# A change to a kernel

A Trainium2 kernel in raw Bass. Each change is traced through the code before it is run; then its result is given, and at the end why.

## The inputs

From the reference program:

~~~python
kernel_name = 'mk_gnn_ffn_d1_gnn_r8_7d7b9e'
_drawn_inputs = setup_inputs
def setup_inputs(seed: int=0):
    np.random.seed(seed)
    _w = jnp.asarray
    def _rec_inputs():
        import jax
        import jax.numpy as jnp
        _gk = jax.random.key(seed)
        x = -6.415e-05 + 1 * jax.random.normal(jax.random.fold_in(_gk, 1), (2500, 512), jnp.float32)
        src = jax.random.randint(jax.random.fold_in(_gk, 2), (80000,), 0, 2500, jnp.int32)
        dst = jnp.minimum((2500 * jax.random.uniform(jax.random.fold_in(_gk, 3), (80000,)) ** 2.0).astype(jnp.int32), 19999)
        _o = jnp.argsort(dst, stable=True)
        src = src[_o]
        dst = dst[_o]
        edge_type_8 = jax.random.randint(jax.random.fold_in(_gk, 12), (80000,), 0, 8, jnp.int32)
        return (x, src, dst, edge_type_8)
    x, src, dst, edge_type_8 = _rec_inputs()
    def _L0_gnn_setup():
        import jax, jax.numpy as jnp
        import numpy as np
        N = 2500
        E = 20000
        D = 512
        R = 8
        key = jax.random.key(seed)
        ks = jax.random.split(key, 8)
        inp = {'input': jax.random.normal(ks[0], (N, D), dtype=jnp.float32), 'heads': jax.random.randint(ks[1], (E,), 0, N), 'tails': jax.random.randint(ks[2], (E,), 0, N), 'rel': jax.random.randint(ks[3], (E,), 0, R), 'W_self': jax.random.normal(ks[4], (D, D), dtype=jnp.float32) * 0.03, 'b_self': jnp.zeros((D,), dtype=jnp.float32), 'W_rel': jax.random.normal(ks[5], (2 * R, D, D), dtype=jnp.float32) * 0.03, 'b_rel': jnp.zeros((2 * R, D), dtype=jnp.float32)}
        return inp
    _L0_gnn_all = _L0_gnn_setup()
    _L0_gnn_in = {k: v for k, v in _L0_gnn_all.items() if k in ('W_self', 'b_self', 'W_rel', 'b_rel')}
    del _L0_gnn_all
    def _L0_ffn_setup():
        import jax, jax.numpy as jnp
        import numpy as np
        BINS = jnp.array([-1.5, -1.0, -0.5, 0.0, 0.5, 1.0, 1.5], dtype=jnp.float32)
        N_BINS = BINS.shape[0] + 1
        INDEX = 0
        key = jax.random.key(seed)
        k1, k2 = jax.random.split(key)
        x = jax.random.normal(k1, (8, 512, 512), dtype=jnp.float32)
        W = jax.random.normal(k2, (N_BINS, 512, 512), dtype=jnp.float32) * 0.02
        return {'x': x, 'W': W}
    _L0_ffn_all = _L0_ffn_setup()
    _L0_ffn_in = {k: v for k, v in _L0_ffn_all.items() if k in ('W',)}
    del _L0_ffn_all
    return {'x': x, 'src': src, 'dst': dst, 'edge_type_8': edge_type_8, 'L0_gnn_W_self': _L0_gnn_in['W_self'], 'L0_gnn_b_self': _L0_gnn_in['b_self'], 'L0_gnn_W_rel': _L0_gnn_in['W_rel'], 'L0_gnn_b_rel': _L0_gnn_in['b_rel'], 'L0_ffn_W': _L0_ffn_in['W']}
def setup_inputs(seed=0):
    import zlib
    import numpy as np
    out = dict(_drawn_inputs(seed))
    spreads = {'L0_gnn_b_self': (0.0, 0.34), 'L0_gnn_b_rel': (0.0, 0.1)}
    factors = {}
    for name, (base, spread) in spreads.items():
        noise = np.random.default_rng([zlib.crc32(name.encode()), seed]).standard_normal(out[name].shape)
        drawn = base * np.exp(spread * noise) if base else spread * noise
        out[name] = jnp.asarray(drawn.astype(out[name].dtype))
    for name, factor in factors.items():
        out[name] = (out[name] * factor).astype(out[name].dtype)
    return out
~~~

## The kernel

This version passes the check below. Parts that the changes do not touch are left out, as marked.

~~~python
import concourse.bass as bass
from concourse import mybir
from contextlib import ExitStack
F32 = mybir.dt.float32
F16 = mybir.dt.float16
I32 = mybir.dt.int32
ALU = mybir.AluOpType
ACT = mybir.ActivationFunctionType
AX_X = mybir.AxisListType.X
P = 128
N = 2500
D = 512
DK = D // P
NT = -(-N // P)
NPAD = NT * P
LAST = N - (NT - 1) * P
R = 8
NW = 2 * R + 1
SELF = NW - 1
E = 80000
# ... lines 21 to 36 stand in the diff
VROWS = R * NPAD
K_BINS = 8
FT = 28
BINS = [-1.5, -1.0, -0.5, 0.0, 0.5, 1.0, 1.5]
# ... lines 41 to 43 left out
assert EC * P == E and STEPS * ITS == NT and LIT * LT == LTD and LIT < R * ITS
for blocks in BLOCKS:
    assert sum(w for _, _, w in blocks) == LTD and blocks[-1][0] + blocks[-1][1] >= EC
    assert all((min(c0 + n, EC) - c0) * P + NT * (GT * P - 1) < (w + GT) * P for c0, n, w in blocks)
for d, c0, n0, its, cols, win in PERMS:
    end = c0 + its * sum(cols)
    assert end in (BLOCKS[d][1][0], PERMS[4][1]) or EC <= end <= ECP
def perm_step(perm, n, u):
    at = PERMS.index(perm)
    return sum(its * len(cols) for _, _, _, its, cols, _ in PERMS[:at]) + len(perm[4]) * (n - perm[2]) + u
# ... lines 54 to 56 left out
CHUNK_A = LT // 2
PER_STEP = [range(0, 4), range(4, 8), range(8, 12), range(12, 18)]
def build(nc, x, src, dst, etype, w_self, b_self, w_rel, b_rel, w_ffn, out):
    ctx = ExitStack()
    with ctx:
        def sb(name, shape, dt):
            return ctx.enter_context(nc.sbuf_tensor(name, shape, dt))
        def sem(name):
            return ctx.enter_context(nc.semaphore(name))
        table = [nc.dram_tensor(f"table{d}", (VROWS, 2 * D), F16) for d in range(2)]
        rows = nc.dram_tensor("ffn_rows", (NPAD, 2 * D), I32)
# ... lines 68 to 73 left out
        acc = sb("acc", [P, NT * D], F32)
        gath = sb("gath", [P, LT * 2 * D], F16)
# ... lines 76 to 78 left out
        ea = [gf[:, e0 + ECP * i:e0 + ECP * (i + 1)] for i in range(5)]
        e_src, e_dst, e_type = (a.bitcast(I32) for a in ea[0:3])
        e_bin, e_pos = ea[3], ea[4]
        e_tmp = [gf[:, ECP * i:ECP * (i + 1)].bitcast(I32) for i in range(2)]
        b0 = e0 + 5 * ECP
# ... lines 84 to 88 left out
        xin = gath[:, 8192:12288].bitcast(F32).rearrange("p (s n) -> p s n", s=4)
        ftmp = gath[:, 12288:16384].bitcast(F32).rearrange("p (s n) -> p s n", s=4)
        trow = sb("trow", [P, 4, 2 * D], F16)
# ... lines 92 to 94 left out
        code_hi0, code_lo0 = sb("code_hi0", [P, ECP], F32), sb("code_lo0", [P, ECP], F32)
        c1 = 28672
        e_hi = [code_hi0[:, :], big[:, c1:c1 + 2 * ECP].bitcast(F32)]
        e_lo = [code_lo0[:, :], big[:, c1 + 2 * ECP:c1 + 4 * ECP].bitcast(F32)]
        e_row = [big[:, c:c + ECP] for c in (32768, c1 + 4 * ECP)]
# ... lines 100 to 105 left out
        loc = sb("loc", [P, 2 * LTD + 4], F16)
# ... lines 107 to 119 left out
        before = sb("before", [P, P], F32)
# ... lines 121 to 126 left out
        ex = sb("ex", [P, 12], I32)
        exf = sb("exf", [P, 12, K_BINS], I32)
        ssf = sb("ssf", [P, K_BINS], F32)
        st = sb("st", [P, NT, 6], F32)
        mv = sb("mv", [P, NT, 2], F32)
        ln = sb("ln", [P, 6, NT], F32)
# ... lines 133 to 139 left out
        fgi = sb("fgi", [P, FT], I32)
        fsi = sb("fsi", [P, FT], I32)
        fbin = sb("fbin", [1, FT], I32)
# ... lines 143 to 145 left out
        bank = [ctx.enter_context(nc.psum_tensor(f"bank{i}", [P, D], F32)) for i in range(8)]
        pj = bank[0:2]
# ... lines 148 to 150 left out
        ld_x = [sem(f"ld_x{i}") for i in range(ITS)]
# ... lines 152 to 156 left out
        ld_x2 = [sem(f"ld_x2{i}") for i in range(4)]
# ... lines 158 to 179 left out
        code_used = sem("code_used")
# ... lines 181 to 185 left out
        acc_zero = sem("acc_zero")
        got = [sem(f"got{i}") for i in range(LT)]
        idx_copied = sem("idx_copied")
        wf_sq = sem("wf_sq")
# ... lines 190 to 196 stand in the diff
        f_x1 = sem("f_x1")
        f_code = sem("f_code")
        f_used = sem("f_used")
        f_perm = sem("f_perm")
# ... lines 201 to 209 left out
        def w_dram(w):
            return w_self if w == SELF else w_rel[w]
        @block.sync
        def _(sp):
            xg = x[0:(NT - 1) * P, :].rearrange("(t p) d -> p t d", p=P)
            accv = acc[:, :].rearrange("p (t d) -> p t d", t=NT)
            sp.wait_ge(pads, 1)
            for tile, edges in ((e_src, src), (e_dst, dst), (e_type, etype)):
                sp.dma_start(tile[:, 0:EC], edges.rearrange("(p f) -> p f", p=P)).then_inc(ld_edges, 16)
            for g in range(ITS):
                hi = min(STEPS * (g + 1), NT - 1)
                sp.dma_start(accv[:, STEPS * g:hi, :], xg[:, STEPS * g:hi, :]).then_inc(ld_x[g], 16)
            sp.wait_ge(pads, 2)
            sp.dma_start(accv[0:LAST, NT - 1, :], x[(NT - 1) * P:N, :]).then_inc(ld_x[ITS - 1], 16)
            for i, w in enumerate(w_order):
                if i >= 4:
                    sp.wait_ge(squares, i - 3)
                sp.dma_start(wraw[(i + 2) % 4].rearrange("p (c d) -> p c d", c=DK),
                             w_dram(w).rearrange("(c p) d -> p c d", p=P)).then_inc(ld_sq[(i + 2) % 4], 16)
                if i == 3:
                    sp.wait_ge(pads, 3)
                    for row in (0, 32):
                        sp.dma_start(braw[row + SELF:row + NW, :],
                                     b_self.rearrange("(a d) -> a d", a=1)).then_inc(ld_b, 16)
                        sp.dma_start(braw[row:row + SELF, :], b_rel).then_inc(ld_b, 16)
            def w_chunk(w, q, own=None):
                sp.wait_ge(wt_mm, 4 * w + q + 4)
# ... lines 237 to 239 left out
                sp.dma_start(wstage[:, :, :], source).then_inc(ld_wc, 16)
            def store_rows(w, q, u, d, r):
                sp.wait_ge(proj_read, NT * w + STEPS * q + u + 3)
                sp.dma_start(table[d].ap()[bass.ds((r * NT + STEPS * q + u) * P, P), :],
                             trow[:, u, :]).then_inc(row_out[u], 16)
            def relation(w, d, own=None):
                with sp.Fori(0, DK) as q:
# ... lines 247 to 251 left out
            with sp.Fori(0, R) as w:
                relation(w, 0)
            with sp.Fori(R, 2 * R - 1) as w:
                relation(w, 1)
            relation(2 * R - 1, 1, w_self)
            for k in range(K_BINS):
                if k == 0:
                    sp.wait_ge(proj_read, NT * NW + 2)
                else:
                    sp.wait_ge(wf_lo, k)
                sp.dma_start(wfraw.rearrange("p (c o) -> p c o", c=DK),
                             w_ffn[k].rearrange("(c p) o -> p c o", p=P)).then_inc(ld_wf, 16)
            sp.wait_ge(agg, 2 * LTD + LT)
            def load_x(j, u, n=P):
                sp.dma_start(xin[0:n, u, :], x[bass.ds(j * P, n), :]).then_inc(ld_x2[u], 16)
            for u in range(STEPS):
                load_x(u, u)
            with sp.Fori(1, ITS - 1) as i:
                for u in range(STEPS):
                    sp.wait_ge(x1_done, STEPS * i + u - STEPS + 1)
                    load_x(STEPS * i + u, u)
            for u in range(STEPS):
# ... lines 274 to 286 stand in the diff
            nc.gpsimd.iota(dif[:, :], pattern=[[1, P]], base=0, channel_multiplier=-1)
            nc.gpsimd.iota(difw[:, :], pattern=[[1, NW]], base=0, channel_multiplier=-1)
            nc.gpsimd.iota(node1[:, :], pattern=[[P, NT]], base=1, channel_multiplier=1).then_inc(consts_i, 1)
            pool.wait_ge(y_ready, NT)
            nc.gpsimd.memset(acc[:, :], 0.0).then_inc(acc_zero, 1)
            def gather_set(i, d, which):
                v0, v1 = (0, CHUNK_A) if which == 0 else (CHUNK_A, LT)
                pool.wait_ge(agg, LT * i + v1)
                nc.gpsimd.tensor_copy(gidr[:, v0:v1], gidx[:, bass.ds(LT * i + v0, v1 - v0)]).then_inc(idx_copied, 1)
                pool.wait_ge(idx_copied, 2 * i + which + 1)
                pool.nop(nofuse=True)
# ... lines 298 to 301 left out
            for d in range(2):
                pool.wait_ge(lists, 2 * d + 1)
                for u in range(4):
                    pool.wait_ge(row_out[u], 16 * (1 + R * ITS * (d + 1)))
                begin, full = LIT * d, BLOCKS[d][0][2] // LT
                with pool.Fori(begin, begin + full) as i:
                    for which in range(2):
                        gather_set(i, d, which)
                pool.wait_ge(lists, 2 * d + 2)
# ... lines 311 to 316 stand in the diff
            pool.wait_ge(f_x1, 16 * NT)
            def fetch(t):
                pool.indirect_dma_start(out=frow[:, t % 4, :].bitcast(I32), out_offset=None, in_=rows.ap(),
                                        in_offset=bass.IndirectOffsetOnAxis(ap=fgi[:, t:t + 1], axis=0)
# ... lines 321 to 335 left out
        def _(act):
            nc.scalar.sem_inc(agg_read, 3)
            nc.scalar.sem_inc(f_yT, 2)
            for i, w in enumerate(w_order):
# ... lines 340 to 344 left out
                nc.scalar.activation(trow[:, 0:2, :].rearrange("p s n -> p (s n)"), wraw[(i + 2) % 4], ACT.Square,
                                     accum_out=ssq[:, w:w + 1]).then_inc(squares, 1)
                if i == 5:
                    act.wait_ge(root, 1)
                    nc.scalar.activation(ln[:, 1, :], ln[:, 0, :], ACT.Sqrt).then_inc(root, 1)
                if i == 10:
                    with act.Fori(0, NT // 2) as j:
                        for u in range(2):
                            act.wait_ge(yt_mm, 2 * j + u + 1)
                            nc.scalar.copy(yT[:, 0, :, bass.ds((2 * j + u) * P, P)],
                                           pj[u][:, :].rearrange("p (k n) -> p k n", k=DK)).then_inc(yt_hi, 1)
            act.wait_ge(ld_b, 64)
            nc.scalar.activation(trow[0:NW, 2, 0:D], braw[0:NW, :], ACT.Square, scale=1.0 / 32,
                                 accum_out=ssq[0:NW, NW:NW + 1]).then_inc(squares, 1)
            def w_high(buf, c, q):
                act.wait_ge(wt_mm, c + 1)
                nc.scalar.activation(wmov[:, buf, 0, q, :] if isinstance(q, int) else
                                     wmov[:, buf, 0].rearrange("p k n -> p (k n)")[:, bass.ds(q * D, D)],
                                     wt[:, :], ACT.Copy, scale=ex[:, 3:4].bitcast(F32)).then_inc(wt_hi, 1)
# ... lines 364 to 367 left out
            def row_high(w, q, u):
                act.wait_ge(proj, NT * w + STEPS * q + u + 1)
                act.wait_ge(row_out[u], 16 * (ITS * w + q + 1))
                nc.scalar.activation(trow[:, u, 0:D], pj[u % 2][:, :], ACT.Copy,
                                     scale=2.0 ** -14).then_inc(proj_hi, 1)
            def multiply_codes(n, u, perm):
                d, cols = perm[0], perm[4]
                act.wait_ge(hot_ready, perm_step(perm, n, u) + 1)
                act.nop(nofuse=True)
                for v in range(cols[u]):
                    s = (u % 2) * 5 + v
                    f = perm_column(perm, n, u, v)
                    nc.scalar.activation(ohr[:, s, 1, :], ohr[:, s, 0, :], ACT.Copy, scale=e_lo[d][:, bass.ds(f, 1)])
                    last = nc.scalar.activation(ohr[:, s, 0, :], ohr[:, s, 0, :], ACT.Copy,
                                                scale=e_hi[d][:, bass.ds(f, 1)])
                last.then_inc(code_ready, 1)
            def iteration(w, nxt, q, perm, chunk):
                for u in range(STEPS):
                    row_high(w, q, u)
                    if u == 2 and chunk:
                        w_high(nxt, 4 * (w + 1) + q, q)
                    if perm and u < len(perm[4]):
                        multiply_codes(ITS * (w - 1) + q, u, perm)
            def relation(w, nxt, perm):
                with act.Fori(0, DK) as q:
                    iteration(w, nxt, q, perm, True)
                iteration(w, nxt, DK, perm, False)
            relation(0, 1, None)
            with act.Fori(0, 3) as pair:
                for par in range(2):
                    relation(2 * pair + par + 1, par, PERMS[0])
            relation(7, 0, PERMS[0])
            for perm, first in ((PERMS[1], 8), (PERMS[2], 12)):
                with act.Fori(0, 2) as pair:
                    for par in range(2):
                        relation(2 * pair + par + first, 1 - par, perm)
            for perm in PERMS[3:]:
                with act.Fori(perm[2], perm[2] + perm[3]) as n:
                    for u in range(len(perm[4])):
                        multiply_codes(n, u, perm)
            for u in range(4):
                act.wait_ge(row_out[u], 16 * (1 + 2 * R * ITS))
            for k in range(K_BINS):
# ... lines 411 to 413 left out
                nc.scalar.activation(trow[:, 0:2, :].rearrange("p s n -> p (s n)"), wfraw, ACT.Square,
                                     accum_out=ssf[:, k:k + 1]).then_inc(wf_sq, 1)
                act.wait_ge(small_in, 13 + k)
                nc.scalar.activation(wf[:, 4096 * k:4096 * k + 2048], wfraw, ACT.Copy,
                                     scale=exf[:, 3, k:k + 1].bitcast(F32)).then_inc(wf_hi, 1)
# ... lines 419 to 432 stand in the diff
                    nc.scalar.copy(fyT[:, u % 2, :], pj[u % 2][:, :].bitcast(F16)).then_inc(f_yT, 1)
        @block.tensor
        def _(pe):
            nc.tensor.sem_inc(code_used, 2)
            nc.tensor.sem_inc(agg, LT)
# ... lines 438 to 440 left out
            def offsets(base, n_bins=NT, wins=None, d=0):
                wins = wins or [w // GT for _, _, w in BLOCKS[d]]
# ... lines 443 to 456 left out
            with pe.Fori(0, NT // 4) as i:
                for u in range(4):
                    pe.wait_ge(y_ready, 4 * i + u + 1)
                    pe.wait_ge(yt_lo, 4 * i + u + 1)
                    for k in range(DK):
                        mm = nc.tensor.transpose(pj[u % 2][:, k * P:(k + 1) * P], ytmp[:, u, k * P:(k + 1) * P],
# ... lines 463 to 470 left out
                mm.then_inc(wt_mm, 1)
            pe.wait_ge(ld_sq[(NW - 1 + 2) % 4], 16 * ((NW - 1) // 4 + 1))
            raw0 = wraw[(NW - 1 + 2) % 4]
# ... lines 474 to 484 stand in the diff
                    yh = big[:, bass.ds(k * NPAD + j * P, P)]
                    yl = big[:, bass.ds((DK + k) * NPAD + j * P, P)]
                    nc.tensor.matmul(ps, yh, wmov[:, buf, 0, k, :], start=False, stop=False)
                    nc.tensor.matmul(ps, yh, wmov[:, buf, 1, k, :], start=False, stop=False)
                    mm = nc.tensor.matmul(ps, yl, wmov[:, buf, 0, k, :], start=False, stop=(k == DK - 1))
                mm.then_inc(proj, 1)
            def permute(n, u, perm):
                cols, win = perm[4:6]
                pe.wait_ge(code_ready, perm_step(perm, n, u) + 1)
                for v in range(cols[u]):
                    s = (u % 2) * 5 + v
                    for h in range(2):
                        mm = nc.tensor.matmul(pm[h][:, 0:win], ohr[:, s, h, :], ohc[:, s, 0:win], start=False,
                                              stop=False, skip_group_check=True)
                mm.then_inc(code_used, 1)
# ... lines 500 to 510 left out
            def sum_tiles(i, vs):
                for v in vs:
                    t = LT * i + v
                    ps = ag[v // GT % 3][:, :]
                    if v % GT == 0:
                        pe.wait_ge(oh_ready, t + GT)
                        pe.wait_ge(agg_read, LT // GT * i + v // GT + 1)
                    pe.wait_ge(got[v], 16 * (i + 1))
                    nc.tensor.matmul(ps, oh[:, v, :], gath[:, v * 2 * D:v * 2 * D + D], start=(v % GT == 0),
                                     stop=False)
                    nc.tensor.matmul(ps, oh[:, v, :], gath[:, v * 2 * D + D:(v + 1) * 2 * D], start=False,
# ... lines 522 to 528 stand in the diff
                    if summing is not None:
                        sum_tiles(summing, PER_STEP[u])
                    if perm and u:
                        permute(ITS * (w - 1) + q, u - 1, perm)
            def relation(w, par, perm=None, summing=False, lead=0):
                pe.wait_ge(wt_lo, 4 * (w + 1) + 1)
                pe.nop(nofuse=True)
                at = ITS * (w - R) - 1 if summing else None
                for q in range(lead):
                    iteration(w, par, q, True, perm, None)
                with pe.Fori(lead, DK) as q:
                    iteration(w, par, q, True, perm, at + q if summing else None)
                iteration(w, par, DK, False, perm, at + DK if summing else None)
# ... lines 542 to 544 left out
            with pe.Fori(0, 2) as pair:
                for par in range(2):
                    relation(2 * pair + par + 1, 1 - par, PERMS[0])
            relation(5, 1, PERMS[0])
            offsets(8, d=1)
            for w in range(6, 8):
                relation(w, w % 2, PERMS[0])
            close_block(BLOCKS[0][0][2])
            open_block(1, BLOCKS[0][1][2])
            relation(8, 0, PERMS[1], True, lead=1)
            for w in range(9, 12):
                relation(w, w % 2, PERMS[1], True)
            close_block(BLOCKS[0][1][2])
            open_block(2, BLOCKS[1][0][2])
            with pe.Fori(0, 2) as pair:
                for par in range(2):
                    relation(2 * pair + par + 12, par, PERMS[2], True)
# ... lines 562 to 576 stand in the diff
                        sum_tiles(rest + 2 * k + half, vs)
                    if half == 0:
                        pe.wait_ge(wf_sq, k + 1)
                        pe.wait_ge(small_in, 12 + k)
                        small(pj[0][:, 0:K_BINS], ones[:, :], ssf[:, :]).then_inc(small_out, 1)
            with pe.Fori(rest + 2 * K_BINS, 2 * LIT) as i:
                for vs in PER_STEP:
                    sum_tiles(i, vs)
# ... lines 585 to 589 left out
            def f_transpose(m, slot, uses):
                pe.wait_ge(f_got[slot], 16 * uses)
                pe.wait_ge(f_yT, m + 1)
                for c in range(2 * DK):
                    mm = nc.tensor.transpose(pj[slot % 2][:, :].bitcast(F16)[:, c * P:(c + 1) * P],
                                             frow[:, slot, c * P:(c + 1) * P], ident_h[:, :])
                mm.then_inc(f_tr, 1)
            def f_product(t, slot):
                pe.wait_ge(f_yT, t + 3)
                pe.wait_ge(f_add, t + 1)
                pe.nop(nofuse=True)
                kb = pe.value_load(fbin[0:1, bass.ds(t, 1)], min_val=0, max_val=K_BINS - 1)
                ps = ag[slot % 2][:, :]
                for k in range(DK):
                    wh = wf[:, bass.ds(kb * 4096 + k * D, D)]
                    wl = wf[:, bass.ds(kb * 4096 + 2048 + k * D, D)]
                    yh = fyT[:, slot % 2, k * P:(k + 1) * P]
                    yl = fyT[:, slot % 2, (DK + k) * P:(DK + k + 1) * P]
                    nc.tensor.matmul(ps, yh, wh, start=(k == 0), stop=False)
                    nc.tensor.matmul(ps, yh, wl, start=False, stop=False)
                    mm = nc.tensor.matmul(ps, yl, wh, start=False, stop=(k == DK - 1))
# ... lines 611 to 614 left out
            with pe.Fori(0, FT // 4 - 1) as i:
# ... lines 616 to 624 left out
        def _(dve):
# ... lines 626 to 637 left out
            V.memset(e_src[:, EC:ECP], NPAD)
            V.memset(e_dst[:, EC:ECP], NPAD)
            V.memset(e_type[:, EC:ECP], 0).then_inc(pads, 1)
            V.memset(acc[:, (NT - 1) * D:NT * D], 0.0).then_inc(pads, 1)
            V.memset(ssq[:, :], 0.0)
            V.memset(braw, 0.0).then_inc(pads, 1)
            V.memset(ones[:, :], 1.0)
            V.memset(zeros[:, :], 0.0)
            V.memset(bmov[:, :], 0.0)
            chain(V.memset(ssf[:, :], 0.0))
            dve.wait_ge(consts_i, 1)
            V.tensor_copy(iota_f[:, :], iota_i[:, 0:WIN // GT])
            V.tensor_copy(iota_h[:, :], iota_i[:, :])
            V.tensor_scalar(ident_h[:, :], dif[:, :], 0.0, None, ALU.is_equal)
            V.tensor_scalar(before[:, :], dif[:, :], 0.0, None, ALU.is_gt)
            V.tensor_copy(node1f[:, :], node1[:, :])
            V.tensor_scalar(invalid[:, :], node1[:, :], float(N), -100.0, ALU.is_gt, ALU.mult)
            V.tensor_scalar(selw[:, 0, :], difw[:, :], 0.0, 2.0 ** 13, ALU.is_equal, ALU.mult)
            V.tensor_scalar(selw[:, 1, :], difw[:, :], -32.0, 2.0 ** 13, ALU.is_equal, ALU.mult)
# ... lines 657 to 659 left out
            for w in range(NW):
                last = V.tensor_scalar(sel[:, w, :], ones[:, :], selw[:, 0, w:w + 1], None, ALU.mult)
            chain(last)
            dve.wait_ge(ld_edges, 48)
            def prepare(d):
# ... lines 665 to 668 left out
                chain(V.scalar_tensor_tensor(out=a, in0=e_type, scalar=float(NPAD), in1=other, op0=ALU.mult,
                                             op1=ALU.add))
                chain(V.tensor_scalar(b, a, 11, None, ALU.logical_shift_right))
                chain(V.tensor_scalar(e_pos.bitcast(I32), a, 2047, None, ALU.bitwise_and))
                chain(V.tensor_copy(e_lo[d], e_pos.bitcast(I32)))
                chain(V.tensor_scalar(a, node, P - 1, None, ALU.bitwise_and))
                chain(V.scalar_tensor_tensor(out=e_hi[d], in0=a, scalar=float(VROWS // 2048), in1=b, op0=ALU.mult,
# ... lines 676 to 686 left out
            def rank_bin(m, d, blk, b):
# ... lines 688 to 694 left out
                dve.nop(nofuse=True)
                V.copy_predicated(e_pos[:, cols], ind[:, 0:n].bitcast(I32), scan[:, 0:n]).then_inc(rank, 1)
                dve.wait_ge(rank, m + 3)
            def offsets(out0, bins_out, n_bins, wins, tiles):
# ... lines 699 to 702 left out
                chain(V.tensor_scalar(t, ag[1][0:n_bins, 0:blocks], (group - 1) / 2, 1.0 / group, ALU.add, ALU.mult))
                chain(V.tensor_scalar(t, t, RND, None, ALU.add))
                chain(V.tensor_scalar(t, t, -RND, None, ALU.add))
                for b in range(blocks):
                    cols = slice(b * n_bins, (b + 1) * n_bins)
                    V.tensor_scalar(tbc[0:n_bins, :], ones[0:n_bins, :], tcol[0:n_bins, b:b + 1], None,
                                    ALU.mult).then_inc(small_in, 1)
                    dve.wait_ge(small_out, out0 + 2 + 2 * b)
                    chain(V.scalar_tensor_tensor(out=off[:, cols], in0=ag[0][:, 0:n_bins], scalar=group,
                                                 in1=pre[:, cols], op0=ALU.mult, op1=ALU.add))
# ... lines 713 to 729 left out
            def norm_factors(at):
                V.tensor_scalar(ln[:, 0, :], mv[:, :, 1], 1e-5, None, ALU.add).then_inc(root, 1)
# ... lines 732 to 739 left out
            for g in range(ITS):
                dve.wait_ge(ld_x[g], 32 if g == ITS - 1 else 16)
                for j in range(STEPS * g, STEPS * (g + 1)):
                    last = V.bn_stats(st[:, j, :], acc[:, j * D:(j + 1) * D])
            chain(last)
            for j in range(NT):
                last = V.bn_aggr(mv[:, j, :], st[:, j, :])
            chain(last)
            norm_factors(0)
            def normed(n, u, tile, done):
                V.tensor_scalar(tile[:, u, :], acc[:, bass.ds(n * D, D)], ln[:, 4, bass.ds(n, 1)],
                                ln[:, 5, bass.ds(n, 1)], ALU.add, ALU.mult).then_inc(done, 1)
            def y_low(n, u):
                dve.wait_ge(yt_hi, n + 1)
                V.tensor_tensor(yT[:, 1, :, bass.ds(n * P, P)], pj[u % 2][:, :].rearrange("p (k n) -> p k n", k=DK),
                                yT[:, 0, :, bass.ds(n * P, P)], ALU.subtract).then_inc(yt_lo, 1)
# ... lines 756 to 790 left out
            V.tensor_tensor(bmov[32:64, :], braw[32:64, :], bh[32:64, :], ALU.subtract).then_inc(small_in, 1)
            def w_low(buf, c, q):
                dve.wait_ge(wt_hi, c + 1)
                V.scalar_tensor_tensor(
                    out=wmov[:, buf, 1].rearrange("p k n -> p (k n)")[:, bass.ds(q * D, D)], in0=wt[:, :],
                    scalar=w_scale, in1=wmov[:, buf, 0].rearrange("p k n -> p (k n)")[:, bass.ds(q * D, D)],
                    op0=ALU.mult, op1=ALU.subtract).then_inc(wt_lo, 1)
            for q in range(DK):
                w_low(0, q, q)
            def hot_codes(n, u, perm):
                d, cols, win = perm[0], *perm[4:6]
                back = 2 if len(cols) == 4 else (1, 3, 2)[u]
                dve.wait_ge(code_used, perm_step(perm, n, u) - back + 3)
                for v in range(cols[u]):
                    s = (u % 2) * 5 + v
                    f = perm_column(perm, n, u, v)
                    V.tensor_scalar(ohr[:, s, 0, :], iota_h[:, 0:P], e_row[d][:, bass.ds(f, 1)], None, ALU.is_equal)
                    last = V.tensor_scalar(ohc[:, s, 0:win], iota_h[:, 0:win], e_col[d][:, bass.ds(f, 1)], None,
                                           ALU.is_equal)
                last.then_inc(hot_ready, 1)
            def one_hots(i, vs):
                for v in vs:
                    t = LT * i + v
                    dve.wait_ge(agg, t + 1)
                    V.tensor_scalar(oh[:, v, :], iota_h[:, 0:P], loc[:, bass.ds(t, 1)], None,
                                    ALU.is_equal).then_inc(oh_ready, 1)
            def accumulate(i, vs):
                for v in vs[::GT]:
                    g = LT // GT * i + v // GT
                    j = dve.value_load(lbin[0:1, bass.ds(g, 1)], min_val=0, max_val=NT - 1)
                    tile = acc[:, bass.ds(j * D, D)]
                    dve.wait_ge(agg, LT * i + v + GT + LT)
                    dve.wait_ge(agg_read, g + 3)
                    V.scalar_tensor_tensor(out=tile, in0=ag[v // GT % 3][:, :], scalar=agg_scale, in1=tile,
                                           op0=ALU.mult, op1=ALU.add).then_inc(agg_read, 1)
            def row_low(w, q, u):
                dve.wait_ge(proj_hi, NT * w + STEPS * q + u + 1)
                V.scalar_tensor_tensor(out=trow[:, u, D:2 * D], in0=pj[u % 2][:, :], scalar=2.0 ** -14,
                                       in1=trow[:, u, 0:D], op0=ALU.mult, op1=ALU.subtract).then_inc(proj_read, 1)
            def iteration(w, par, q, perm, sort, chunk, summing):
                for u in range(STEPS):
                    b = STEPS * q + u
                    if perm and u < len(perm[4]):
                        hot_codes(ITS * (w - 1) + q, u, perm)
                    if summing:
                        one_hots(ITS * (w - R) + q - 1, PER_STEP[u])
                    if sort == "rank 0":
                        for blk in range(2):
                            rank_bin(2 * NT + 6 * b + 3 * blk, 0, blk, b)
                    if sort == "count 1":
                        for blk in range(2):
                            count_bin(8 * NT + 2 * b + blk, 1, blk, b)
                    if sort in ("rank 1, block 0", "rank 1, block 1"):
                        blk = int(sort == "rank 1, block 1")
                        rank_bin(10 * NT + 3 * (NT * blk + b), 1, blk, b)
                    row_low(w, q, u)
                    if u == 2 and chunk:
                        w_low(1 - par, 4 * (w + 1) + q, q)
                    if summing:
                        accumulate(ITS * (w - R) + q - 1, PER_STEP[u])
            def relation(w, par, perm=None, sort=None, summing=False, lead=0):
                for q in range(lead):
                    iteration(w, par, q, perm, sort, True, False)
                with dve.Fori(lead, DK) as q:
                    iteration(w, par, q, perm, sort, True, summing)
                iteration(w, par, DK, perm, sort, False, summing)
            def decode(d, blk):
                dve.wait_ge(perm_done, 2 * d + blk + 1)
                win = BLOCKS[d][blk][2]
                start = d * LTD + blk * BLOCKS[d][0][2]
# ... lines 861 to 865 left out
                chain(V.tensor_scalar(part, hi, -1.0 - (per - 1) / 2, 1.0 / per, ALU.add, ALU.mult))
                chain(V.tensor_scalar(part, part, RND, None, ALU.add))
                chain(V.tensor_scalar(loc[:, cols], part, -RND, None, ALU.add))
                chain(V.scalar_tensor_tensor(out=part, in0=loc[:, cols], scalar=-per, in1=whole, op0=ALU.mult,
                                             op1=ALU.add))
                V.scalar_tensor_tensor(out=gidx[:, cols], in0=part, scalar=2048.0, in1=lo, op0=ALU.mult,
# ... lines 872 to 874 left out
            with dve.Fori(0, 2) as pair:
                for par in range(2):
                    relation(2 * pair + par + 1, 1 - par, PERMS[0])
            prepare(1)
            relation(5, 1, PERMS[0], "count 1")
            dve.sem_inc(small_in, 1)
            offsets(6, lbin[:, LTD // GT:2 * LTD // GT], NT, [w // GT for _, _, w in BLOCKS[1]], GT)
            relation(6, 0, PERMS[0], "rank 1, block 0")
            relation(7, 1, PERMS[0], "rank 1, block 1")
# ... lines 884 to 886 left out
            relation(8, 0, PERMS[1], summing=True, lead=1)
            for w in range(9, 12):
                relation(w, w % 2, PERMS[1], summing=True)
            decode(0, 1)
            with dve.Fori(0, 2) as pair:
# ... lines 892 to 929 stand in the diff
                def chain_k(ins):
                    loop_at[0] += 1
                    ins.then_inc(step, 1)
                    dve.wait_ge(step, base + 5 * k + loop_at[0])
                f = [exf[:, c, bass.ds(k, 1)] for c in range(12)]
                chain_k(V.tensor_scalar(f[0].bitcast(F32), pj[0][:, bass.ds(k, 1)], 1e-30, None, ALU.add))
                chain_k(V.tensor_scalar(f[1], f[0], 23, None, ALU.logical_shift_right))
                chain_k(V.tensor_scalar(f[2], f[1], 1.0, None, ALU.add))
                chain_k(V.tensor_scalar(f[4], f[2], 1, None, ALU.logical_shift_right))
                V.tensor_scalar(f[5], f[4], -1.0, 204.0, ALU.mult, ALU.add)
# ... lines 940 to 984 stand in the diff
            chain(V.tensor_copy(fb[:, 1, :], invalid[:, :]))
            for edge in BINS:
                chain(V.scalar_tensor_tensor(out=fb[:, 1, :], in0=fb[:, 0, :], scalar=edge * YS, in1=fb[:, 1, :],
                                             op0=ALU.is_gt, op1=ALU.add))
# ... lines 989 to 993 left out
            for b in range(K_BINS):
# ... lines 995 to 997 left out
                chain(V.copy_predicated(fb[:, 3, :], fb[:, 2, :].bitcast(I32), fb[:, 4, :]))
            slot_places(fb[:, 3, :], fb[:, 5, :], fb[:, 6, :], fb[:, 7, :])
            for n in range(NT):
# ... lines 1001 to 1003 left out
                V.tensor_scalar(fsa[:, n % 4, :], iota_f[:, 0:P], fb[:, 6, n:n + 1], node1f[:, n:n + 1],
                                ALU.is_equal, ALU.mult).then_inc(f_code, 1)
# ... lines 1006 to 1008 left out
            chain(V.tensor_scalar(fd[:, 1, :], fd[:, 0, :], 0.0, float(2 ** 20), ALU.is_lt, ALU.mult))
            V.tensor_tensor(fsi[:, :], fd[:, 1, :], fd[:, 0, :], ALU.add).then_inc(f_idx, 1)
            def f_sum(i, u, reused):
# ... lines 1012 to 1014 left out
                    if reused:
                        dve.wait_ge(f_out[u], 16 * i)
                    V.scalar_tensor_tensor(out=fout[:, u, :], in0=ag[u % 2][:, :],
                                           scalar=exf[:, 7, bass.ds(kb, 1)].bitcast(F32),
                                           in1=frow[:, u, 2 * D:4 * D].bitcast(F32), op0=ALU.mult,
# ... lines 1020 to 1022 left out
            with dve.Fori(1, FT // 4) as i:
# ... lines 1024 to 1041 left out
~~~

## The check

Each version is built for the chip and then run in the instruction-level simulator with its race detector on. The run must end, and the outputs must be finite and agree with the reference within bounds. A version can fail by a data race, a semaphore race, a deadlock, NaN or inf, wrong values, a read of memory that it has not written, or a refusal by the build. The simulator fills memory that was never written with NaN and refuses most reads of bytes that still belong to an earlier tile. The race detector takes semaphore waits and drains, with what follows from them, as order. Queue order serves between TensorE's matmuls and transposes, except in the row-tile case below; on another engine it does not order a compute instruction's write after an earlier compute instruction's read, whatever the distance. It also counts as data races, when nothing orders them, two engines on one PSUM bank and 32-partition quadrant, reads included; two matmuls from different row tiles of one tiling mode into one bank and quadrant; and two Pool instructions in which different Q7 cores both read or both write the same 16 partitions, the cores being counted from each operand's start partition. A wait on an engine's compute instruction covers its earlier compute instructions. Most reads of SBUF or PSUM bytes last written under another tensor's name are refused, padding included.

## Change 1, to the kernel above

~~~diff
--- before.py
+++ after.py
@@ -21,16 +21,16 @@
 EC = E // P
 STEPS = 4
 ITS = NT // STEPS
-ECP = 636
+ECP = 630
 GT = 2
 BLOCKS = [[(0, 350, 388), (350, 275, 314)], [(0, 300, 338), (300, 325, 364)]]
 BC = 350
 WIN = 388
 PERMS = [(0, 0, 0, 35, (4, 3, 3), 388), (0, 350, 35, 20, (5, 5, 4), 314), (1, 0, 55, 20, (5, 5, 5), 338),
-         (1, 300, 75, 5, (5, 5, 5), 364), (1, 375, 80, 13, (5, 5, 5, 5), 364)]
+         (1, 300, 75, 10, (5, 4, 4, 4), 364), (1, 470, 85, 8, (5, 5, 5, 5), 364)]
 SLOTS = 10
-SELF_SUMS = ITS - 1
-PERM_SUMS = 13
+SELF_ITS = NT // 2
+PERM_SUMS = 8
 LTD = 702
 LT = 18
 LIT = LTD // LT
@@ -190,7 +190,7 @@
         wf_hi = sem("wf_hi")
         wf_lo = sem("wf_lo")
         x1_done = sem("x1_done")
-        f_y = sem("f_y")
+        f_norm = sem("f_norm")
         f_hi = sem("f_hi")
         f_lo = sem("f_lo")
         f_rows = [sem(f"f_rows{i}") for i in range(4)]
@@ -274,13 +274,15 @@
                 j = NT - STEPS + u
                 sp.wait_ge(x1_done, j - STEPS + 1)
                 load_x(j, u, P if j < NT - 1 else LAST)
+            with sp.Fori(0, NT) as j:
+                sp.wait_ge(x1_done, j + 1)
+                sp.dma_start(rows.ap()[bass.ds(j * P, P), D:2 * D],
+                             acc[:, bass.ds(j * D, D)].bitcast(I32)).then_inc(f_x1, 16)
             with sp.Fori(0, ITS) as i:
                 for u in range(STEPS):
                     j = STEPS * i + u
                     sp.wait_ge(f_lo, j + 1)
                     sp.dma_start(rows.ap()[bass.ds(j * P, P), 0:D], trow[:, u, :].bitcast(I32)).then_inc(f_rows[u], 16)
-                    sp.dma_start(rows.ap()[bass.ds(j * P, P), D:2 * D],
-                                 acc[:, bass.ds(j * D, D)].bitcast(I32)).then_inc(f_x1, 16)
         @block.gpsimd
         def _(pool):
             nc.gpsimd.iota(iota_i[:, :], pattern=[[1, WIN]], base=0, channel_multiplier=0)
@@ -311,6 +313,11 @@
                 with pool.Fori(begin + full, begin + LIT) as i:
                     for which in range(2):
                         gather_set(i, d, which)
+            with pool.Fori(0, ITS) as i:
+                for u in range(STEPS):
+                    pool.wait_ge(f_hi, STEPS * i + u + 1)
+                    nc.gpsimd.tensor_tensor(trow[:, u, D:2 * D], ftmp[:, u, :], trow[:, u, 0:D],
+                                            ALU.subtract).then_inc(f_lo, 1)
             pool.wait_ge(f_idx, 1)
             for u in range(4):
                 pool.wait_ge(f_rows[u], 16 * ITS)
@@ -419,14 +426,22 @@
             act.wait_ge(wf_sq, K_BINS)
             act.wait_ge(root, 3)
             nc.scalar.activation(ln[:, 1, :], ln[:, 0, :], ACT.Sqrt).then_inc(root, 1)
+            act.wait_ge(f_norm, 1)
+            def norm_high(i, u, reused):
+                j = STEPS * i + u
+                row = acc[:, bass.ds(j * D, D)]
+                scale, shift = ln[:, 5, bass.ds(j, 1)], ln[:, 2, bass.ds(j, 1)]
+                if reused:
+                    act.wait_ge(f_lo, j - STEPS + 1)
+                    act.wait_ge(f_rows[u], 16 * i)
+                    act.nop(nofuse=True)
+                nc.scalar.activation(ftmp[:, u, :], row, ACT.Identity, bias=shift, scale=scale)
+                nc.scalar.activation(trow[:, u, 0:D], row, ACT.Identity, bias=shift, scale=scale).then_inc(f_hi, 1)
             for u in range(STEPS):
-                act.wait_ge(f_y, u + 1)
-                nc.scalar.copy(trow[:, u, 0:D], ftmp[:, u, :]).then_inc(f_hi, 1)
+                norm_high(0, u, False)
             with act.Fori(1, ITS) as i:
                 for u in range(STEPS):
-                    act.wait_ge(f_y, STEPS * i + u + 1)
-                    act.wait_ge(f_rows[u], 16 * i)
-                    nc.scalar.copy(trow[:, u, 0:D], ftmp[:, u, :]).then_inc(f_hi, 1)
+                    norm_high(i, u, True)
             with act.Fori(0, FT // 4) as i:
                 for u in range(4):
                     act.wait_ge(f_tr, 4 * i + u + 1)
@@ -474,11 +489,10 @@
             for q in range(DK):
                 w_transpose(q, [raw0[:, oc * D + q * P:oc * D + (q + 1) * P] for oc in range(DK)])
             stage = [wstage[:, oc, :] for oc in range(DK)]
-            def project(w, buf, q, u):
-                j = STEPS * q + u
+            def project(w, buf, j, slot):
                 pe.wait_ge(proj_read, NT * w + j + 1)
                 pe.nop(nofuse=True)
-                ps = pj[u % 2][:, :]
+                ps = pj[slot][:, :]
                 nc.tensor.matmul(ps, sel[:, :, :].rearrange("p w n -> p (w n)")[:, bass.ds(w * P, P)], bmov[:, :],
                                  start=True, stop=False)
                 for k in range(DK):
@@ -522,7 +536,7 @@
                                      stop=(v % GT == GT - 1)).then_inc(agg, 1)
             def iteration(w, buf, q, chunk, perm, summing):
                 for u in range(STEPS):
-                    project(w, buf, q, u)
+                    project(w, buf, STEPS * q + u, u % 2)
                     if u == 2 and chunk:
                         pe.wait_ge(ld_wc, 16 * (4 * w + q + 1))
                         w_transpose(4 * (w + 1) + q, stage)
@@ -562,15 +576,22 @@
             close_block(BLOCKS[1][0][2])
             open_block(3, BLOCKS[1][1][2])
             pe.wait_ge(wt_lo, 4 * NW + 1)
-            iteration(SELF, 0, 0, False, PERMS[3], None)
-            with pe.Fori(1, ITS) as q:
-                iteration(SELF, 0, q, False, PERMS[3], LIT + q - 1)
+            for u in range(STEPS):
+                if u % 2 == 0:
+                    project(SELF, 0, u // 2, u // 2)
+                permute(PERMS[3][2], u, PERMS[3])
+            with pe.Fori(1, SELF_ITS) as q:
+                for u in range(STEPS):
+                    if u % 2 == 0:
+                        project(SELF, 0, 2 * q + u // 2, u // 2)
+                    sum_tiles(LIT + q - 1, PER_STEP[u])
+                    permute(PERMS[3][2] + q, u, PERMS[3])
             with pe.Fori(0, PERM_SUMS) as i:
                 for u in range(STEPS):
-                    sum_tiles(LIT + SELF_SUMS + i, PER_STEP[u])
+                    sum_tiles(LIT + (SELF_ITS - 1) + i, PER_STEP[u])
                     permute(PERMS[4][2] + i, u, PERMS[4])
             close_block(BLOCKS[1][1][2])
-            rest = LIT + SELF_SUMS + PERM_SUMS
+            rest = LIT + (SELF_ITS - 1) + PERM_SUMS
             with pe.Fori(0, K_BINS) as k:
                 for half in range(2):
                     for vs in PER_STEP:
@@ -892,38 +913,40 @@
                 for par in range(2):
                     relation(2 * pair + par + 12, par, PERMS[2], summing=True)
             decode(1, 0)
-            def self_step(q, u, groups):
-                b = STEPS * q + u
+            def self_step(b, slot, groups):
                 tile = acc[:, bass.ds(b * D, D)]
                 dve.wait_ge(proj, NT * SELF + b + 1)
                 dve.wait_ge(agg_read, groups + 3)
-                V.scalar_tensor_tensor(out=tile, in0=pj[u % 2][:, :], scalar=self_scale, in1=tile, op0=ALU.mult,
+                V.scalar_tensor_tensor(out=tile, in0=pj[slot][:, :], scalar=self_scale, in1=tile, op0=ALU.mult,
                                        op1=ALU.add).then_inc(proj_read, 1)
                 dve.wait_ge(proj_read, NT * SELF + b + 3)
+            def hots_ahead(i, u):
+                one_hots(i + (u == STEPS - 1), PER_STEP[(u + 1) % STEPS])
+            dve.wait_ge(code_used, perm_step(PERMS[3], PERMS[3][2], 0) + 2)
             for u in range(STEPS):
-                if u < len(PERMS[3][4]):
-                    hot_codes(PERMS[3][2], u, PERMS[3])
-                self_step(0, u, LTD // GT)
-            with dve.Fori(1, ITS) as q:
-                for u in range(STEPS):
-                    if u < len(PERMS[3][4]):
-                        hot_codes(PERMS[3][2] + q, u, PERMS[3])
-                    one_hots(LIT + q - 1, PER_STEP[u])
-                    self_step(q, u, LT // GT * (LIT + q - 1) + PER_STEP[u][0] // GT)
+                hot_codes(PERMS[3][2], u, PERMS[3])
+                if u % 2 == 0:
+                    self_step(u // 2, u // 2, LTD // GT)
+            one_hots(LIT, PER_STEP[0])
+            with dve.Fori(1, SELF_ITS) as q:
+                for u in range(STEPS):
+                    hot_codes(PERMS[3][2] + q, u, PERMS[3])
+                    hots_ahead(LIT + q - 1, u)
+                    if u % 2 == 0:
+                        self_step(2 * q + u // 2, u // 2, LT // GT * (LIT + q - 1) + PER_STEP[u][0] // GT)
                     accumulate(LIT + q - 1, PER_STEP[u])
-            dve.wait_ge(code_used, perm_step(PERMS[4], PERMS[4][2], 0) + 2)
             with dve.Fori(0, PERM_SUMS) as i:
                 for u in range(STEPS):
                     hot_codes(PERMS[4][2] + i, u, PERMS[4])
-                    one_hots(LIT + SELF_SUMS + i, PER_STEP[u])
-                    accumulate(LIT + SELF_SUMS + i, PER_STEP[u])
+                    hots_ahead(LIT + (SELF_ITS - 1) + i, u)
+                    accumulate(LIT + (SELF_ITS - 1) + i, PER_STEP[u])
             decode(1, 1)
-            rest = LIT + SELF_SUMS + PERM_SUMS
+            rest = LIT + (SELF_ITS - 1) + PERM_SUMS
             base = steps[0]
             with dve.Fori(0, K_BINS) as k:
-                for vs in PER_STEP:
-                    one_hots(rest + 2 * k, vs)
-                    accumulate(rest + 2 * k, vs)
+                for u in range(STEPS):
+                    hots_ahead(rest + 2 * k, u)
+                    accumulate(rest + 2 * k, PER_STEP[u])
                 dve.wait_ge(small_out, 12 + k)
                 steps[0] = base
                 loop_at = [0]
@@ -940,45 +963,37 @@
                 chain_k(V.tensor_scalar(f[6], f[4], 41.0, None, ALU.add))
                 V.tensor_scalar(f[7], f[6], 23, None, ALU.logical_shift_left)
                 V.tensor_scalar(f[3], f[5], 23, None, ALU.logical_shift_left).then_inc(small_in, 1)
-                for vs in PER_STEP:
-                    one_hots(rest + 2 * k + 1, vs)
-                    accumulate(rest + 2 * k + 1, vs)
+                for u in range(STEPS):
+                    hots_ahead(rest + 2 * k + 1, u)
+                    accumulate(rest + 2 * k + 1, PER_STEP[u])
                 dve.wait_ge(wf_hi, k + 1)
                 V.scalar_tensor_tensor(out=wf[:, bass.ds(4096 * k + 2048, 2048)], in0=wfraw,
                                        scalar=f[3].bitcast(F32), in1=wf[:, bass.ds(4096 * k, 2048)],
                                        op0=ALU.mult, op1=ALU.subtract).then_inc(wf_lo, 1)
             steps[0] = base + 5 * K_BINS
             with dve.Fori(rest + 2 * K_BINS, 2 * LIT) as i:
-                for vs in PER_STEP:
-                    one_hots(i, vs)
-                    accumulate(i, vs)
+                for u in range(STEPS):
+                    hots_ahead(i, u)
+                    accumulate(i, PER_STEP[u])
             dve.wait_ge(agg_read, 2 * LTD // GT + 3)
             with dve.Fori(0, ITS) as i:
-                for u in range(STEPS):
-                    j = STEPS * i + u
-                    tile = acc[:, bass.ds(j * D, D)]
-                    dve.wait_ge(ld_x2[u], 16 * (i + 1))
-                    V.scalar_tensor_tensor(out=tile, in0=tile, scalar=0.0, in1=xin[:, u, :], op0=ALU.max,
-                                           op1=ALU.add).then_inc(x1_done, 1)
-                    dve.wait_ge(x1_done, j + 1)
-                    last = V.bn_stats(st[:, bass.ds(j, 1), :].rearrange("p a s -> p (a s)"), tile)
+                for u in range(STEPS + 1):
+                    if u < STEPS:
+                        tile = acc[:, bass.ds((STEPS * i + u) * D, D)]
+                        dve.wait_ge(ld_x2[u], 16 * (i + 1))
+                        V.scalar_tensor_tensor(out=tile, in0=tile, scalar=0.0, in1=xin[:, u, :], op0=ALU.max,
+                                               op1=ALU.add).then_inc(x1_done, 1)
+                    if u:
+                        j = STEPS * i + u - 1
+                        dve.wait_ge(x1_done, j + 1)
+                        last = V.bn_stats(st[:, bass.ds(j, 1), :].rearrange("p a s -> p (a s)"),
+                                          acc[:, bass.ds(j * D, D)])
             chain(V.memset(fb[:, 3, :], FAR))
             for j in range(NT):
                 last = V.bn_aggr(mv[:, j, :], st[:, j, :])
             chain(last)
             norm_factors(2)
-            def f_low(n, u):
-                dve.wait_ge(f_hi, n + 1)
-                V.tensor_tensor(trow[:, u, D:2 * D], ftmp[:, u, :], trow[:, u, 0:D], ALU.subtract).then_inc(f_lo, 1)
-            normed(0, 0, ftmp, f_y)
-            with dve.Fori(0, ITS - 1) as i:
-                for u in range(STEPS):
-                    normed(STEPS * i + u + 1, (u + 1) % 4, ftmp, f_y)
-                    f_low(STEPS * i + u, u)
-            for u in range(STEPS):
-                if u < STEPS - 1:
-                    normed(NT - STEPS + u + 1, u + 1, ftmp, f_y)
-                f_low(NT - STEPS + u, u)
+            V.tensor_tensor(ln[:, 2, :], ln[:, 4, :], ln[:, 5, :], ALU.mult).then_inc(f_norm, 1)
             xcol = acc[:, :].rearrange("p (t d) -> p t d", t=NT)[:, :, 0]
             chain(V.tensor_tensor(fb[:, 0, :], xcol, ln[:, 4, :], ALU.add))
             chain(V.tensor_tensor(fb[:, 0, :], fb[:, 0, :], ln[:, 5, :], ALU.mult))
~~~

### Trace

**1. Hunks.**
- H1: `ECP` 636 to 630; `PERMS[3]` becomes 10 trips of (5,4,4,4), `PERMS[4]` 8 trips from column 470; `SELF_ITS` = 10, `PERM_SUMS` = 8.
- H2: semaphore `f_y` becomes `f_norm`.
- H3: SP stores `acc` to `rows[:, D:2D]` in its own loop on `x1_done`.
- H4: Pool computes `trow[:, u, D:2D]` from `ftmp`; waits `f_hi`, increments `f_lo`.
- H5: ACT writes `ftmp` and `trow[:, u, 0:D]` from `acc`, `ln[:, 5]`, `ln[:, 2]`.
- H6, H7: `project` takes tile and slot.
- H8: PE self phase, two projections a trip, `permute` in the same `u`.
- H9: DVE self phase, `hots_ahead`, new `code_used` wait.
- - H10: `hots_ahead` in the late loops, `bn_stats` one step later, `f_low` and the `normed` calls on `ftmp` removed, `ln[:, 2]` written.

**2. Constants.** `PERMS[3]` ends at 300 + 10·17 = 470 = `PERMS[4][1]`. `PERMS[4]` ends at 470 + 8·20 = 630, within 625..630. The trip starts agree: 75 + 10 = 85. `rest` = 39 + 9 + 8 = 56; 56 + 16 = 72; the last loop runs 72..77. The old value was also 39 + 4 + 13 = 56. During the self and permute phases sums reach i = 55, and the first gather block of d = 1 has 338 // 18 = 18 trips, i = 39..56. Trip 56 ends at column 324 of the block, below 338, so none of these needs `decode(1, 1)`. The lookahead at i = 55, u = 3 reads `loc` for i = 56, tiles 0..3, also block 0. Smaller `ECP` shrinks buffers; 28672 + 6·630 = 32452 stays under 32768.

**3. Lookahead past the end.** In the last trip i = 77, u = 3 gives `one_hots(78, range(0, 4))`, t = 1404..1407. `loc` has 2·702 + 4 = 1408 columns, so the index is in bounds. The waits `agg >= t + 1` need at most 1408; `agg` reaches 18 + 1404 = 1422. Are columns 1404..1407 written? `decode` writes `loc[:, cols]` from `start = d * LTD + blk * ...` with width `win`; the last block covers 702 + 338 .. 1404. No printed line writes the four extra columns. The passing version declares them and never reads them: its `one_hots` stops at t = 1403. The DVE opening lines 626 to 637 and other stretches are left out, so a memset of `loc` there is neither shown nor excluded. On the printed lines this is a read of unwritten SBUF as a pointer scalar; the resulting `oh[:, 0:4]` is never consumed, and `is_equal` against NaN gives 0. The extra `+ 4` suggests the padding was provided for such a read. The point stays open, and it comes only at the last summing trip.

**4. `oh` reuse.** `one_hots` for t waits `agg >= t + 1`, which with the preload of 18 means PE finished tile t − 18, same slot v. At (i, u), the tiles of group u + 1 need trip i − 1's sums of the same group: PE did those a trip earlier. At u = 3 tiles 0..3 of i + 1 need tiles 0..3 of i, done at u = 0. `oh_ready` counts stay in t order: `one_hots(LIT, PER_STEP[0])` supplies 702..705, then 706 onward. No cycle arises, as PE's `sum_tiles(i, u)` needs only one-hots issued one step earlier.

**5. `ohr`/`ohc` slots in `PERMS[3]`.** With four columns groups `back` = 2; slot is `(u % 2) * 5 + v`. Let S be the first step of `PERMS[3]`: 105 + 60 + 60 = 225. `code_used` is 2 + finished steps. The new wait is `code_used >= 227`, all 225 earlier steps finished, which covers the parity change from three groups. Step s waits s + 1, so step s − 2 is finished, same slot. `PERMS[3]` to `PERMS[4]` keeps parity (40 steps), so the removed wait is not needed. Can the wait for 227 be met? It comes after `decode(1, 0)`, which already waits for the block's close.

**6. Cycle in the self phase?** Trip q, u = 0: DVE `hot_codes`, one-hots, `self_step(2q)` waiting `proj`, then `accumulate`. PE: `project(2q)` waits `proj_read >= 320 + 2q + 1`; preload 2 means tile 2q − 2 (same bank `pj[0]`) was read. Then `sum_tiles`, then `permute`, which needs ACT's `code_ready`, which needs `hot_ready`, issued before `self_step`. DVE's `hot_codes(u)` needs permute step s − 2, earlier in PE order than anything DVE holds back. ACT runs `PERMS[3:]` in a free loop. No cycle. `self_step` waits `agg_read >= groups + 3`: q = 1, u = 2 gives 351 + 4 accumulations, those of u = 0, 1. This orders the `acc` write after earlier accumulates, and the closing `proj_read` wait orders later ones.

**7. SP store of `acc`.** It waits `x1_done >= j + 1`, the last write of tile j. Later accesses to `acc` by DVE and ACT are reads. The two halves of `rows` are disjoint columns; Pool waits `f_x1 >= 320` and `f_rows[u] >= 80`.

**8. `bn_stats` shift.** Each reads tile j after `x1_done >= j + 1`. u = 4 handles tile 4i + 3. `chain(V.memset(...))` precedes `bn_aggr` and covers earlier DVE instructions.

**9. `ln[:, 2]` write.** It reads `ln[:, 4]`, `ln[:, 5]` from `norm_factors(2)`, whose tail is left out; the old `normed` read the same two at this place without a wait, so a closing chain is needed there in both versions. Whether `norm_factors` reads `ln[:, 2]` earlier is left out; a wait on its last instruction covers the earlier ones. Value: x·s + m·s equals (x + m)·s up to fp32 rounding.

**10. ACT `norm_high`.** `ftmp[:, u]` rewrite waits `f_lo >= j − 3`, Pool's read for tile j − 4. `trow[:, u, 0:D]` waits `f_rows[u] >= 16·i`, the store of the previous trip. First trip: `trow[:, 0:2]` was written by the `Square` activations, covered by `act.wait_ge(wf_sq, K_BINS)`. `ftmp` aliases `gath`; `f_norm` follows DVE's `agg_read` wait, so gathers and PE reads are done. Scale and bias as dynamic pointers: `multiply_codes` uses a dynamic `scale`; a dynamic `bias` after the `nop` is new but the same kind of operand. `f_hi` on the second activation covers the first.

**11. Pool subtract.** All operands are SBUF and start at partition 0, so each Q7 core keeps its own 16 partitions. It waits `f_hi >= j + 1`; ACT had waited `f_rows[u]`, which orders the `trow[:, u, D:2D]` write after the previous DMA read. SP waits `f_lo >= j + 1` before storing. Mixed fp32 and fp16 inputs on GpSimd: the Trainium skill does not say whether this is refused; its page "GPSIMD Engine Reference" states that the ordinary elementwise path computes in fp32.

**12. Weighing.** Semaphore counts, slots and banks close in steps 2, 4 to 8, 10 and 11. The one open access is the read of `loc[:, 1404:1408]` in trip i = 77. The printed memsets do not name `loc`, `decode` stops at 1404, and the passing version had no reader of these columns that would have forced a write. On the printed lines the read is certain on every schedule, and the forecast is a read of never-written memory there; a memset among the omitted lines would turn it into a pass.

Verdict before the run: it reads memory that it has not written, or goes out of bounds (chance of passing: 45 in 100).

### Result

The version read memory that it had not written, or went out of bounds.

~~~text
RuntimeError: Attempt to read data for sbuf tensor loc (id: 19) accessed memory that's uninitialized
~~~

## Trying a fix

Step 3 found it. The message's tensor `loc` is read at columns 1404..1407 by `hots_ahead(i, u)` in trip i = 77, u = 3, while `decode` fills columns only up to 1404. Those four columns need a defined value before the loops, likely absent from the left-out lines.

~~~diff
--- before.py
+++ after.py
@@ -666,4 +666,5 @@
             V.memset(zeros[:, :], 0.0)
             V.memset(bmov[:, :], 0.0)
+            V.memset(loc[:, 2 * LTD:2 * LTD + 4], -1.0)
             chain(V.memset(ssf[:, :], 0.0))
             dve.wait_ge(consts_i, 1)
~~~

The memset fills exactly the four padding columns, and the following `chain` wait covers it before every reader. No `decode` writes them later, and -1.0 matches no index, so the unused one-hots become zero. No semaphore count and no space total changes. The remaining risk is a second fault in the final phase, hidden so far: the Pool subtraction with mixed dtypes, the ScalarE bias operand, or left-out aliases of `oh` or `loc`. Chance of passing: 83 in 100.

The patched version passed the check.

The run confirms that the missing write was the only fault the check met, which settles the "likely absent" that the cause guessed of left-out lines; the patched version was not run on a chip. The patch quiets the check: the surplus one-hots are still built, now from defined data, and feed no matmul, as before. It gives up no overlap. The other place to mend is the lookahead of the last trip, which could be left out.

## Why change 1 failed

The rule comes from the check: most reads of memory that nothing wrote are refused, and this read of a pointer scalar is one of them, whether or not its result is used. Before the change the last loop's `one_hots` stopped at t = 1403, the last column that `decode` fills, so the padding had no reader.

By the printed code only the checker objects: `sum_tiles` ends at i = 77, so the one-hots built for trip 78 feed no matmul (not run on a chip).

The trace in hindsight. Step 3 decided it, with the right columns and the right trip. It left open whether a left-out memset covers the padding of `loc`; the message shows that none did. Its remark that the `+ 4` was provided for such a read was a guess that no run settles. Step 9 rested on the unseen tail of `norm_factors`, step 10 assumed that a dynamic `bias` is accepted, and step 11 left mixed fp32 and fp16 inputs on GpSimd open. The patched version adds one memset and touches none of these, so the build and the simulator accept all three, which settles nothing about the chip.

To carry over. When a loop is changed to prepare the next trip's operands one step ahead, compute the index of the lookahead in the last trip. Check not only that it lies inside the tensor but that some instruction wrote those columns, padding included.
